# A change to a kernel

A Trainium2 kernel in raw Bass. Each change is traced through the code before it is run; then its result is given, and at the end why.

## The inputs

The reference program's inputs, by name, type and shape:

~~~text
dense_ctx: float32 [2048, 16]
ids: int32 [2048, 32]
tbl_0: float32 [1250, 64]
tbl_1: float32 [1250, 64]
tbl_2: float32 [1250, 64]
tbl_3: float32 [1250, 64]
tbl_4: float32 [125000, 64]
tbl_5: float32 [125000, 64]
tbl_6: float32 [125000, 64]
tbl_7: float32 [1250, 64]
tbl_8: float32 [1250, 64]
tbl_9: float32 [1250, 64]
tbl_10: float32 [12500, 64]
tbl_11: float32 [1250, 64]
tbl_12: float32 [12500, 64]
tbl_13: float32 [1000, 64]
tbl_14: float32 [1000, 64]
tbl_15: float32 [1000, 64]
tbl_16: float32 [12500, 64]
tbl_17: float32 [1250, 64]
tbl_18: float32 [1250, 64]
tbl_19: float32 [1250, 64]
tbl_20: float32 [12500, 64]
tbl_21: float32 [12500, 64]
tbl_22: float32 [1250, 64]
tbl_23: float32 [1000, 64]
tbl_24: float32 [1000, 64]
tbl_25: float32 [1250, 64]
tbl_26: float32 [1000, 64]
tbl_27: float32 [1250, 64]
tbl_28: float32 [12500, 64]
tbl_29: float32 [1000, 64]
tbl_30: float32 [1000, 64]
tbl_31: float32 [1000, 64]
W_top1: float32 [512, 512]
b_top1: float32 [512]
W_top2: float32 [512, 256]
b_top2: float32 [256]
W_top3: float32 [256, 1]
L0_rec_w: float32 [496, 64, 64]
~~~

## The kernel

This version passes the check below.

~~~python
from contextlib import ExitStack
import concourse.bass as bass
import numpy as np
from concourse import mybir
FIELDS, EMBED, BATCH, DENSE = 32, 64, 2048, 16
H1, H2 = 512, 256
P = 128
TB = 512
TILES = BATCH // TB
BLOCKS = TB // P
TWINS = FIELDS // 2
def pair_row(i, j):
    return i * (2 * FIELDS - i - 1) // 2 + j - i - 1
def chunk_order():
    chunks = []
    for i in range(FIELDS - 2, -1, -1):
        chunks += [("twin", i, m) for m in range(i // 2 + 1, TWINS)]
        if i % 4 == 0:
            chunks.append(("odd", i, i // 4))
    return chunks
CHUNKS = chunk_order()
STEP = 4
STEPS = len(CHUNKS) // STEP
UNITS = len(CHUNKS) // 2
SLOTS = 32 // 2
ZBANKS = 4
TWIN_CHUNKS = [c for c in CHUNKS if c[0] == "twin"]
ODD = FIELDS // 4
LAG = 2
WG = 8
WGROUPS = len(TWIN_CHUNKS) // WG
WCOLS = WG * P
MLP = H1 // P + H2 // P + 1
def chunk_pairs(chunk):
    kind, i, m = chunk
    if kind == "twin":
        return [(i, 2 * m), (i, 2 * m + 1)]
    return [(4 * m, 4 * m + 1), (4 * m + 2, 4 * m + 3)]
def z_row(c, half):
    bank, step, group = c // (STEP * SLOTS), c % (STEP * SLOTS) // STEP, c % STEP
    return bank * P + 32 * group + 2 * step + half
def dense_row(d):
    return (ZBANKS - 1) * P + 32 * (d // 4) + 28 + d % 4
def tile_schedule():
    group_end = {}
    seen = 0
    for c, chunk in enumerate(CHUNKS):
        if chunk[0] == "twin":
            seen += 1
            if seen % WG == 0:
                group_end[seen // WG - 1] = c // STEP
    ev = [("W", 0), ("W", 1), ("W", 2), ("T", 0), ("R",), ("Z", ZBANKS - 1), ("T", 1), ("M", 0),
          ("T", 2), ("M", 1)]
    next_t, next_m = 3, 2
    for t in range(STEPS):
        lowest = min(i for _, i, _ in CHUNKS[STEP * t:STEP * t + STEP])
        while next_t < TWINS and lowest <= (35 if next_t <= 6 else 33) - 2 * next_t:
            ev.append(("T", next_t))
            next_t += 1
        ev.append(("S", t))
        ev += [("W", g + 3) for g in range(WGROUPS - 3) if group_end[g] == t]
        if next_m < MLP:
            ev.append(("M", next_m))
            next_m += 1
        if t == MLP:
            ev.append(("D",))
        if t >= SLOTS and (t - LAG) % SLOTS == SLOTS - 1:
            ev.append(("Z", t // SLOTS - 1))
    return ev
SCHEDULE = tile_schedule()
GATHER_RING, MOV_RING, W_RING, RAW_RING, PROD_RING = 8, 6, 4, 3, 6
CHUNK_OF_ODD = {m: c for c, (kind, _, m) in enumerate(CHUNKS) if kind == "odd"}
TWIN_INDEX = {c: n for n, c in enumerate(c for c, x in enumerate(CHUNKS) if x[0] == "twin")}
def last_unit_of_source(i):
    mine = [c for c, (kind, a, m) in enumerate(CHUNKS) if a == i or (kind == "odd" and i == 4 * m + 2)]
    return max(mine) // 2
def last_unit_of_group(g):
    return max(c for c, n in TWIN_INDEX.items() if n // WG == g) // 2
def mov_slot(i):
    return (FIELDS - 2 - i) % MOV_RING
def mov_uses(i):
    slot = mov_slot(i)
    per = len(range(slot, FIELDS - 1, MOV_RING))
    return per, (FIELDS - 2 - i) // MOV_RING + 1
def w_uses(g):
    return len(range(g % W_RING, WGROUPS, W_RING)), g // W_RING + 1
def tower_kernel(nc, ids, tables, dense, w_twin, w_odd, w1, b1, w2, b2, w3, out):
    fp32, f32r, i32 = mybir.dt.float32, mybir.dt.float32r, mybir.dt.int32
    ALU, ACT = mybir.AluOpType, mybir.ActivationFunctionType
    w_split = nc.dram_tensor("w_split", (WGROUPS, P, WCOLS), fp32, kind="Internal").ap()
    with ExitStack() as ctx:
        def sb(name, shape, dt=fp32):
            return ctx.enter_context(nc.sbuf_tensor(name, shape, dt))
        def ps(name, shape):
            return ctx.enter_context(nc.psum_tensor(name, shape, fp32))
        def sem(name):
            return ctx.enter_context(nc.semaphore(name))
        ids_sb = sb("ids_sb", [P, BLOCKS * FIELDS], i32)
        rows = sb("rows", [P, GATHER_RING, BLOCKS, P])
        vT = sb("vT", [P, TWINS, TB])
        v_odd = sb("v_odd", [P, 2, TB])
        halves = sb("halves", [P, 2, 2, TB], f32r)
        mov = sb("mov", [P, MOV_RING, 2, TB], f32r)
        w_raw = sb("w_raw", [P, RAW_RING, WCOLS])
        w_ring = sb("w_ring", [P, W_RING, WCOLS], f32r)
        w_odd_raw = sb("w_odd_raw", [P, ODD, 2, EMBED])
        w_odd_sb = sb("w_odd_sb", [P, ODD, 3, EMBED], f32r)
        prod = sb("prod", [P, PROD_RING, 2, TB])
        sel = sb("sel", [P, SLOTS, 32])
        ident = sb("ident", [P, P])
        z_sb = sb("z_sb", [P, ZBANKS, TB])
        h1_sb = sb("h1_sb", [P, H1 // P, TB])
        h2_sb = sb("h2_sb", [P, H2 // P, TB])
        y_sb = sb("y_sb", [1, TB])
        w1_sb = sb("w1_sb", [P, ZBANKS, H1])
        w2_sb = sb("w2_sb", [P, H1 // P, H2])
        w3_sb = sb("w3_sb", [P, H2 // P])
        b1_sb = sb("b1_sb", [P, H1 // P])
        b2_sb = sb("b2_sb", [P, H2 // P])
        proj = [ps(f"proj{n}", [P, 2, TB]) for n in range(2)]
        z_ps = [ps(f"z_ps{n}", [P, TB]) for n in range(2)]
        turn_ps = ps("turn_ps", [P, TB])
        mlp_ps = ps("mlp_ps", [P, TB])
        s_passed = sem("waits_passed")
        s_ids = sem("ids_loaded")
        s_rows = [sem(f"rows_gathered{n}") for n in range(GATHER_RING)]
        s_ident = sem("ident_made")
        s_sel = sem("sel_made")
        s_par = sem("parameters_loaded")
        s_oraw = sem("w_odd_loaded")
        s_ohi = sem("w_odd_hi")
        s_olo = sem("w_odd_split")
        s_raw = [sem(f"w_raw_loaded{n}") for n in range(RAW_RING)]
        s_whi = sem("w_hi")
        s_wsp = sem("w_split_done")
        s_scr = [sem(f"w_stored{n}") for n in range(W_RING)]
        s_w = [sem(f"w_loaded{n}") for n in range(W_RING)]
        s_turn = sem("turned")
        s_vt = sem("vt_written")
        s_hi = sem("e_hi")
        s_lo = sem("e_lo")
        s_mov = [sem(f"mov_loaded{n}") for n in range(MOV_RING)]
        s_vodd = [sem(f"v_odd_loaded{n}") for n in range(2)]
        s_proj = sem("projected")
        s_prod = sem("multiplied")
        s_red = sem("reduced")
        s_z = sem("z_copied")
        s_dense = sem("dense_loaded")
        s_tower = sem("tower_summed")
        s_act = sem("tower_activated")
        s_out = sem("out_stored")
        block = ctx.enter_context(nc.Block())
        def wait(eng, s, tile, per_tile, count):
            value = tile * per_tile + count
            if not isinstance(tile, int) or value > 0:
                eng.wait_ge(s, value)
            if not isinstance(tile, int) and eng in alone:
                eng.sem_inc(s_passed, 1)
        alone = []
        def over_tiles(eng, body):
            body(0)
            with eng.Fori(1, TILES) as tile:
                body(tile)
        @block.gpsimd
        def _(pool):
            alone.append(pool)
            pool.memset(ident[:, :], 0.0).then_inc(s_ident, 1)
            pool.wait_ge(s_ident, 1)
            pool.affine_select(out=ident[:, :], in_=ident[:, :], compare_op=ALU.not_equal, fill=1.0,
                               base=0, pattern=[[-1, P]], channel_multiplier=1).then_inc(s_ident, 1)
            def body(tile):
                for n in range(GATHER_RING):
                    wait(pool, s_rows[n], tile, 2 * 128, 0)
                pool.dma_start(ids_sb[:, :], ids[tile, :, :]).then_inc(s_ids, 16)
                wait(pool, s_ids, tile, 16, 16)
                for k in range(TWINS):
                    wait(pool, s_turn, tile, TWINS, k - GATHER_RING + 1)
                    for blk in range(BLOCKS):
                        for half in range(2):
                            field = 2 * (TWINS - 1 - k) + half
                            at = blk * FIELDS + field
                            pool.indirect_dma_start(
                                rows[:, k % GATHER_RING, blk, half * EMBED:(half + 1) * EMBED], None,
                                tables[field],
                                bass.IndirectOffsetOnAxis(ap=ids_sb[:, at:at + 1], axis=0),
                            ).then_inc(s_rows[k % GATHER_RING], 16)
            over_tiles(pool, body)
        @block.sync
        def _(sp):
            alone.append(sp)
            def load_raw(g):
                if g >= RAW_RING:
                    sp.wait_ge(s_wsp, g - RAW_RING + 1)
                for half in range(2):
                    sp.dma_start(w_raw[half * EMBED:(half + 1) * EMBED, g % RAW_RING, :],
                                 w_twin[g, :, :]).then_inc(s_raw[g % RAW_RING], 16)
            def store_split(g):
                sp.wait_ge(s_wsp, g + 1)
                sp.dma_start(w_split[g, :, :], w_ring[:, g % W_RING, :].bitcast(fp32)).then_inc(s_scr[g % W_RING], 16)
            def weights(tile, g):
                if isinstance(tile, int):
                    for n in ([0, 1] if g == 0 else [g + 1]):
                        if n < WGROUPS:
                            load_raw(n)
                    if g:
                        store_split(g - 1)
                    return
                before = g - W_RING if g >= W_RING else max(range(g % W_RING, WGROUPS, W_RING))
                wait(sp, s_proj, tile, UNITS, last_unit_of_group(before) + 1 - (UNITS if g < W_RING else 0))
                sp.wait_ge(s_scr[g % W_RING], 16 * w_uses(g)[1])
                sp.dma_start(w_ring[:, g % W_RING, :].bitcast(fp32), w_split[g, :, :]).then_inc(s_w[g % W_RING], 16)
            def sources(tile, k):
                m = TWINS - 1 - k
                wait(sp, s_lo, tile, TWINS, k + 1)
                for i in (2 * m + 1, 2 * m):
                    if i == FIELDS - 1:
                        continue
                    before = i + MOV_RING
                    if before <= FIELDS - 2:
                        wait(sp, s_proj, tile, UNITS, last_unit_of_source(before) + 1)
                    else:
                        before = min(x for x in range(FIELDS - 1) if mov_slot(x) == mov_slot(i))
                        wait(sp, s_proj, tile, UNITS, last_unit_of_source(before) + 1 - UNITS)
                    src = halves[(i % 2) * EMBED:(i % 2 + 1) * EMBED, k % 2, :, :].bitcast(fp32)
                    for half in range(2):
                        sp.dma_start(mov[half * EMBED:(half + 1) * EMBED, mov_slot(i), :, :].bitcast(fp32),
                                     src).then_inc(s_mov[mov_slot(i)], 16)
                if m % 2 == 0:
                    g = m // 2
                    wait(sp, s_vt, tile, TWINS, k + 1)
                    if g + 2 < ODD:
                        wait(sp, s_prod, tile, UNITS, CHUNK_OF_ODD[g + 2] // 2 + 1)
                    else:
                        wait(sp, s_prod, tile, UNITS, CHUNK_OF_ODD[g % 2] // 2 + 1 - UNITS)
                    for half in range(2):
                        sp.dma_start(v_odd[half * EMBED:(half + 1) * EMBED, g % 2, :],
                                     vT[EMBED:P, m + half, :]).then_inc(s_vodd[g % 2], 16)
            def dense_rows(tile):
                wait(sp, s_tower, tile, MLP, H1 // P - MLP)
                for q in range(4):
                    sp.dma_start(z_sb[32 * q + 28:32 * q + 32, ZBANKS - 1, :],
                                 dense[tile, 4 * q:4 * q + 4, :]).then_inc(s_dense, 16)
            def result(tile):
                wait(sp, s_act, tile, MLP, 1)
                sp.dma_start(out[tile - 1, :, :], y_sb[:, :]).then_inc(s_out, 16)
            def body(tile):
                first = isinstance(tile, int)
                for ev in SCHEDULE:
                    if ev[0] == "W":
                        weights(tile, ev[1])
                    elif ev[0] == "T":
                        sources(tile, ev[1])
                    elif ev[0] == "D":
                        dense_rows(tile)
                    elif ev == ("M", MLP - 1) and not first:
                        result(tile)
                if first:
                    store_split(WGROUPS - 1)
            over_tiles(sp, body)
            result(TILES)
            sp.wait_ge(s_out, 16 * TILES + 16)
        @block.scalar
        def _(act):
            for half in range(2):
                act.dma_start(w_odd_raw[half * EMBED:(half + 1) * EMBED, :, :, :], w_odd).then_inc(s_oraw, 16)
            act.dma_start(w1_sb[:, :, :], w1).then_inc(s_par, 16)
            act.dma_start(w2_sb[:, :, :], w2).then_inc(s_par, 16)
            act.dma_start(w3_sb[:, :], w3).then_inc(s_par, 16)
            act.dma_start(b1_sb[:, :], b1).then_inc(s_par, 16)
            act.dma_start(b2_sb[:, :], b2).then_inc(s_par, 16)
            act.sem_inc(s_act, 1)
            act.sem_inc(s_out, 16)
            act.wait_ge(s_oraw, 32)
            act.wait_ge(s_ohi, 1)
            act.activation(w_odd_sb[:, :, 0:3:2, :], w_odd_raw[:, :, :, :], ACT.Copy).then_inc(s_ohi, 1)
            act.wait_ge(s_par, 80)
            def weights_hi(g):
                act.wait_ge(s_raw[g % RAW_RING], 32 * (g // RAW_RING + 1))
                if g >= W_RING:
                    act.wait_ge(s_proj, last_unit_of_group(g - W_RING) + 1)
                    act.wait_ge(s_scr[g % W_RING], 16 * (g // W_RING))
                act.activation(w_ring[:, g % W_RING, :], w_raw[:, g % RAW_RING, :], ACT.Copy).then_inc(s_whi, 1)
            def turned(tile, k):
                m = TWINS - 1 - k
                wait(act, s_turn, tile, TWINS, k + 1)
                if k == 0:
                    wait(act, s_prod, tile, UNITS, 0)
                act.activation(vT[:, m, :], turn_ps[:, :], ACT.Copy).then_inc(s_vt, 1)
                before = m + 2 if k >= 2 else 1 - k
                for i in (2 * before, 2 * before + 1):
                    if i < FIELDS - 1:
                        per, use = mov_uses(i)
                        wait(act, s_mov[mov_slot(i)], tile, 32 * per, 32 * (use if k >= 2 else use - per))
                act.activation(halves[:, k % 2, 0, :], turn_ps[:, :], ACT.Copy).then_inc(s_hi, 1)
            def tower(tile, n, banks):
                mlp_ps = banks[n % len(banks)]
                wait(act, s_tower, tile, MLP, n + 1 - MLP)
                if n < H1 // P:
                    act.activation(h1_sb[:, n, :], mlp_ps[:, :], ACT.Relu,
                                   bias=b1_sb[:, n:n + 1]).then_inc(s_act, 1)
                elif n < MLP - 1:
                    c = n - H1 // P
                    act.activation(h2_sb[:, c, :], mlp_ps[:, :], ACT.Relu,
                                   bias=b2_sb[:, c:c + 1]).then_inc(s_act, 1)
                else:
                    wait(act, s_out, tile, 16, 0)
                    act.activation(y_sb[:, :], mlp_ps[0:1, :], ACT.Copy).then_inc(s_act, 1)
            def z_copy(tile, G):
                wait(act, s_red, tile, STEPS, SLOTS * (G + 1) if G < ZBANKS - 1 else 0)
                if G < ZBANKS - 1:
                    act.activation(z_sb[:, G, :], z_ps[G % 2][:, :], ACT.Copy).then_inc(s_z, 1)
                    return
                for q in range(4):
                    part = slice(32 * q, 32 * q + 28)
                    last = act.activation(z_sb[part, G, :], z_ps[G % 2][part, :], ACT.Copy)
                last.then_inc(s_z, 1)
            def body(tile):
                first = isinstance(tile, int)
                for ev in SCHEDULE:
                    if ev[0] == "W" and first:
                        weights_hi(ev[1])
                    elif ev[0] == "T":
                        turned(tile, ev[1])
                    elif ev[0] == "M" and not first:
                        tower(tile, ev[1], [mlp_ps])
                    elif ev[0] == "Z" and not (first and ev[1] == ZBANKS - 1):
                        z_copy(tile, ev[1])
            over_tiles(act, body)
            z_copy(TILES, ZBANKS - 1)
            for n in range(MLP):
                tower(TILES, n, [mlp_ps, turn_ps])
        @block.vector
        def _(dve):
            dve.memset(w_odd_sb[:, :, :, :].bitcast(fp32), 0.0).then_inc(s_ohi, 1)
            dve.memset(sel[:, :, :], 0.0).then_inc(s_sel, 1)
            dve.wait_ge(s_sel, 1)
            flat = sel[:, :, :].rearrange("p s c -> p (s c)")
            for half in range(2):
                last = 34 * (SLOTS - 1) + half
                dve.memset(flat[half * EMBED:(half + 1) * EMBED, half:last + 1:34], 1.0).then_inc(s_sel, 1)
            dve.wait_ge(s_ohi, 2)
            dve.tensor_tensor(w_odd_sb[EMBED:P, :, 0:3:2, :], w_odd_raw[EMBED:P, :, :, :],
                              w_odd_sb[EMBED:P, :, 0:3:2, :].bitcast(fp32), ALU.subtract).then_inc(s_olo, 1)
            def weights_lo(g):
                dve.wait_ge(s_whi, g + 1)
                dve.tensor_tensor(w_ring[EMBED:P, g % W_RING, :], w_raw[EMBED:P, g % RAW_RING, :],
                                  w_ring[EMBED:P, g % W_RING, :].bitcast(fp32), ALU.subtract).then_inc(s_wsp, 1)
            def lo(tile, k):
                wait(dve, s_vt, tile, TWINS, k + 1)
                wait(dve, s_hi, tile, TWINS, k + 1)
                dve.tensor_tensor(halves[:, k % 2, 1, :], vT[:, TWINS - 1 - k, :],
                                  halves[:, k % 2, 0, :].bitcast(fp32), ALU.subtract).then_inc(s_lo, 1)
            def multiply(tile, u):
                a, b = CHUNKS[2 * u], CHUNKS[2 * u + 1]
                wait(dve, s_proj, tile, UNITS, u + 1)
                before = u - PROD_RING if u >= PROD_RING else max(range(u, UNITS, PROD_RING)) - UNITS
                wait(dve, s_red, tile, STEPS, before // 2 + 1)
                if a[0] == b[0] == "twin" and a[2] < b[2]:
                    dve.tensor_tensor(prod[:, u % PROD_RING, :, :], proj[u % 2][:, :, :],
                                      vT[:, a[2]:b[2] + 1:b[2] - a[2], :], ALU.mult).then_inc(s_prod, 1)
                    return
                for n, (kind, _, m) in enumerate((a, b)):
                    if kind == "odd":
                        wait(dve, s_vodd[m % 2], tile, 32 * ODD // 2, 32 * ((ODD - 1 - m) // 2 + 1))
                    target = vT[:, m, :] if kind == "twin" else v_odd[:, m % 2, :]
                    last = dve.tensor_tensor(prod[:, u % PROD_RING, n, :], proj[u % 2][:, n, :], target, ALU.mult)
                last.then_inc(s_prod, 1)
            def body(tile):
                first = isinstance(tile, int)
                for ev in SCHEDULE:
                    if ev[0] == "W" and first:
                        weights_lo(ev[1])
                    elif ev[0] == "T":
                        lo(tile, ev[1])
                    elif ev[0] == "S":
                        multiply(tile, 2 * ev[1])
                        multiply(tile, 2 * ev[1] + 1)
            over_tiles(dve, body)
        @block.tensor
        def _(pe):
            pe.wait_ge(s_ident, 2)
            pe.wait_ge(s_sel, 3)
            pe.wait_ge(s_olo, 1)
            def turn(tile, k):
                wait(pe, s_rows[k % GATHER_RING], tile, 2 * 128, 128 * (k // GATHER_RING + 1))
                wait(pe, s_hi, tile, TWINS, k)
                for blk in range(BLOCKS):
                    last = pe.transpose(turn_ps[:, blk * P:(blk + 1) * P],
                                        rows[:, k % GATHER_RING, blk, :], ident[:, :])
                last.then_inc(s_turn, 1)
            def weights_ready(tile, g):
                if isinstance(tile, int):
                    pe.wait_ge(s_wsp, g + 1)
                else:
                    per, use = w_uses(g)
                    wait(pe, s_w[g % W_RING], tile, 16 * per, 16 * (use - per))
            def source_ready(tile, i):
                per, use = mov_uses(i)
                wait(pe, s_mov[mov_slot(i)], tile, 32 * per, 32 * use)
            def project(tile, u):
                wait(pe, s_prod, tile, UNITS, u - 1)
                for n in range(2):
                    c = 2 * u + n
                    kind, i, m = CHUNKS[c]
                    if kind == "twin":
                        w = TWIN_INDEX[c]
                        if w % WG == 0:
                            weights_ready(tile, w // WG)
                        if m == i // 2 + 1:
                            source_ready(tile, i)
                        wt = w_ring[:, (w // WG) % W_RING, (w % WG) * P:(w % WG + 1) * P]
                        parts = [(wt, i)]
                    else:
                        if m == ODD - 1:
                            source_ready(tile, i + 2)
                        wo = w_odd_sb[:, m, :, :].rearrange("p a l -> p (a l)")
                        parts = [(wo[:, 0:P], i), (wo[:, EMBED:EMBED + P], i + 2)]
                    passes = [(wt, src, part) for wt, src in parts for part in range(2)]
                    for x, (wt, src, part) in enumerate(passes):
                        last = pe.matmul(proj[u % 2][:, n, :], lhsT=wt, rhs=mov[:, mov_slot(src), part, :],
                                         start=(x == 0), stop=(x == len(passes) - 1))
                last.then_inc(s_proj, 1)
            def reduce(tile, t, ago=0):
                bank, slot = t // SLOTS, t % SLOTS
                wait(pe, s_prod, tile, UNITS, 2 * t + 2 - ago * UNITS)
                if slot == 0:
                    wait(pe, s_z, tile, ZBANKS, bank - 1)
                for q in range(STEP):
                    last = pe.matmul(z_ps[bank % 2][32 * q:32 * q + 32, :], lhsT=sel[:, slot, :],
                                     rhs=prod[:, (2 * t + q // 2) % PROD_RING, q % 2, :],
                                     start=(slot == 0), stop=(slot == SLOTS - 1 or t == STEPS - 1))
                last.then_inc(s_red, 1)
            def last_reductions(tile):
                for t in range(STEPS - LAG, STEPS):
                    reduce(tile, t, ago=1)
            def tower(tile, n, banks):
                mlp_ps = banks[n % len(banks)]
                if len(banks) > 1 and n == H1 // P + H2 // P:
                    wait(pe, s_act, tile, MLP, n + 1 - MLP)
                wait(pe, s_act, tile, MLP, n + 2 - len(banks) - MLP)
                if n == 0:
                    pe.wait_ge(s_par, 80)
                    wait(pe, s_z, tile, ZBANKS, -1)
                if n < H1 // P:
                    for G in range(ZBANKS):
                        if n == 0 and G == ZBANKS - 1:
                            wait(pe, s_z, tile, ZBANKS, 0)
                            wait(pe, s_dense, tile, 64, 0)
                        last = pe.matmul(mlp_ps[:, :], lhsT=w1_sb[:, G, n * P:(n + 1) * P], rhs=z_sb[:, G, :],
                                         start=(G == 0), stop=(G == ZBANKS - 1))
                elif n < MLP - 1:
                    c = n - H1 // P
                    for G in range(H1 // P):
                        if len(banks) > 1 and c == 0:
                            wait(pe, s_act, tile, MLP, G + 2 - MLP)
                        last = pe.matmul(mlp_ps[:, :], lhsT=w2_sb[:, G, c * P:(c + 1) * P], rhs=h1_sb[:, G, :],
                                         start=(G == 0), stop=(G == H1 // P - 1))
                else:
                    for G in range(H2 // P):
                        last = pe.matmul(mlp_ps[0:1, :], lhsT=w3_sb[:, G:G + 1], rhs=h2_sb[:, G, :],
                                         start=(G == 0), stop=(G == H2 // P - 1))
                last.then_inc(s_tower, 1)
            def body(tile):
                first = isinstance(tile, int)
                for ev in SCHEDULE:
                    if ev[0] == "T":
                        turn(tile, ev[1])
                    elif ev[0] == "M" and not first:
                        tower(tile, ev[1], [mlp_ps])
                    elif ev[0] == "S":
                        project(tile, 2 * ev[1])
                        if ev[1] >= LAG:
                            reduce(tile, ev[1] - LAG)
                        project(tile, 2 * ev[1] + 1)
                    elif ev[0] == "R" and not first:
                        last_reductions(tile)
            over_tiles(pe, body)
            last_reductions(TILES)
            for n in range(MLP):
                tower(TILES, n, [mlp_ps, turn_ps])
def kernel(**inputs):
    import concourse.bacc as bacc
    from concourse.bass_utils import run_bass_kernel_spmd
    a = {k: np.asarray(v) for k, v in inputs.items()}
    twin_rows = np.array([[pair_row(*p) for p in chunk_pairs(c)] for c in TWIN_CHUNKS])
    odd_rows = np.array([[pair_row(*p) for p in chunk_pairs(CHUNKS[CHUNK_OF_ODD[g]])] for g in range(ODD)])
    z_rows = np.zeros(ZBANKS * P, np.int64)
    for c, chunk in enumerate(CHUNKS):
        for half, p in enumerate(chunk_pairs(chunk)):
            z_rows[z_row(c, half)] = pair_row(*p)
    for d in range(DENSE):
        z_rows[dense_row(d)] = FIELDS * (FIELDS - 1) // 2 + d
    w = a["L0_rec_w"]
    arrays = {
        "ids": a["ids"].reshape(TILES, BLOCKS, P, FIELDS).transpose(0, 2, 1, 3).reshape(TILES, P, BLOCKS * FIELDS),
        "dense": a["dense_ctx"].reshape(TILES, TB, DENSE).transpose(0, 2, 1),
        "w_twin": w[twin_rows].reshape(WGROUPS, WG, 2, EMBED, EMBED).transpose(0, 3, 1, 2, 4)
                  .reshape(WGROUPS, EMBED, WCOLS),
        "w_odd": w[odd_rows].transpose(2, 0, 1, 3),
        "w1": a["W_top1"][z_rows].reshape(ZBANKS, P, H1).transpose(1, 0, 2),
        "b1": a["b_top1"].reshape(H1 // P, P).T,
        "w2": a["W_top2"].reshape(H1 // P, P, H2).transpose(1, 0, 2),
        "b2": a["b_top2"].reshape(H2 // P, P).T,
        "w3": a["W_top3"].reshape(H2 // P, P).T,
    }
    arrays |= {f"tbl_{f}": a[f"tbl_{f}"] for f in range(FIELDS)}
    arrays = {k: np.ascontiguousarray(v) for k, v in arrays.items()}
    nc = bacc.Bacc("TRN2", target_bir_lowering=False, num_devices=1)
    ap = {k: nc.dram_tensor(k, v.shape, mybir.dt.from_np(v.dtype), kind="ExternalInput").ap()
          for k, v in arrays.items()}
    out = nc.dram_tensor("out", (TILES, 1, TB), mybir.dt.float32, kind="ExternalOutput").ap()
    tower_kernel(nc, ap["ids"], [ap[f"tbl_{f}"] for f in range(FIELDS)], ap["dense"], ap["w_twin"], ap["w_odd"],
                 ap["w1"], ap["b1"], ap["w2"], ap["b2"], ap["w3"], out)
    r = run_bass_kernel_spmd(nc, [arrays], core_ids=[0])
    return r.results[0]["out"].reshape(BATCH, 1)
~~~

## The check

Each version is built for the chip and then run in the instruction-level simulator with its race detector on. The run must end, and the outputs must be finite and agree with the reference within bounds. A version can fail by a data race, a semaphore race, a deadlock, NaN or inf, wrong values, a read of memory that it has not written, or a refusal by the build. The simulator fills memory that was never written with NaN and refuses most reads of bytes that still belong to an earlier tile.

## Change 1, to the kernel above

~~~diff
--- before.py
+++ after.py
@@ -41,7 +41,9 @@
     return bank * P + 32 * group + 2 * step + half
 def dense_row(d):
     return (ZBANKS - 1) * P + 32 * (d // 4) + 28 + d % 4
-def tile_schedule():
+GATHER_RING, MOV_RING, W_RING, RAW_RING, PROD_RING = 8, 6, 8, 3, 6
+def tile_schedule(first):
+    gather, ahead = 3.1, W_RING - 1
     group_end = {}
     seen = 0
     for c, chunk in enumerate(CHUNKS):
@@ -49,16 +51,25 @@
             seen += 1
             if seen % WG == 0:
                 group_end[seen // WG - 1] = c // STEP
-    ev = [("W", 0), ("W", 1), ("W", 2), ("T", 0), ("R",), ("Z", ZBANKS - 1), ("T", 1), ("M", 0),
-          ("T", 2), ("M", 1)]
-    next_t, next_m = 3, 2
+    ev = [("W", g) for g in range(3)]
+    if first:
+        ev += [("T", 0)] + [("W", g) for g in range(3, 5)] + [("T", 1)] + [("W", g) for g in range(5, ahead)]
+        ev += [("T", 2)]
+    else:
+        ev += [("T", 0), ("R",), ("Z", ZBANKS - 1), ("T", 1), ("M", 0), ("T", 2), ("M", 1)]
+        ev += [("W", g) for g in range(3, ahead)]
+    next_t, next_m, clock = 3, 2, 3 * gather + 2
     for t in range(STEPS):
         lowest = min(i for _, i, _ in CHUNKS[STEP * t:STEP * t + STEP])
-        while next_t < TWINS and lowest <= (35 if next_t <= 6 else 33) - 2 * next_t:
+        while next_t < TWINS and (
+                lowest <= 31 - 2 * next_t or clock >= gather * (next_t + 1) + 1 and lowest <= 33 - 2 * next_t
+                if first else lowest <= (35 if next_t <= 6 else 33) - 2 * next_t):
             ev.append(("T", next_t))
+            clock = max(clock, gather * (next_t + 1) + 2)
             next_t += 1
+        clock += 1
         ev.append(("S", t))
-        ev += [("W", g + 3) for g in range(WGROUPS - 3) if group_end[g] == t]
+        ev += [("W", g + ahead) for g in range(WGROUPS - ahead) if group_end[g] == t]
         if next_m < MLP:
             ev.append(("M", next_m))
             next_m += 1
@@ -67,8 +78,6 @@
         if t >= SLOTS and (t - LAG) % SLOTS == SLOTS - 1:
             ev.append(("Z", t // SLOTS - 1))
     return ev
-SCHEDULE = tile_schedule()
-GATHER_RING, MOV_RING, W_RING, RAW_RING, PROD_RING = 8, 6, 4, 3, 6
 CHUNK_OF_ODD = {m: c for c, (kind, _, m) in enumerate(CHUNKS) if kind == "odd"}
 TWIN_INDEX = {c: n for n, c in enumerate(c for c, x in enumerate(CHUNKS) if x[0] == "twin")}
 def last_unit_of_source(i):
@@ -132,7 +141,8 @@
         s_olo = sem("w_odd_split")
         s_raw = [sem(f"w_raw_loaded{n}") for n in range(RAW_RING)]
         s_whi = sem("w_hi")
-        s_wsp = sem("w_split_done")
+        s_wsp = sem("w_split_by_vector")
+        s_wsp2 = sem("w_split_by_gpsimd")
         s_scr = [sem(f"w_stored{n}") for n in range(W_RING)]
         s_w = [sem(f"w_loaded{n}") for n in range(W_RING)]
         s_turn = sem("turned")
@@ -156,6 +166,15 @@
                 eng.wait_ge(s, value)
             if not isinstance(tile, int) and eng in alone:
                 eng.sem_inc(s_passed, 1)
+        def split_done(eng, g):
+            if g < W_RING:
+                eng.wait_ge(s_wsp, g + 1)
+            else:
+                eng.wait_ge(s_wsp2, g - W_RING + 1)
+        def weights_lo(eng, g, done):
+            eng.wait_ge(s_whi, g + 1)
+            eng.tensor_tensor(w_ring[EMBED:P, g % W_RING, :], w_raw[EMBED:P, g % RAW_RING, :],
+                              w_ring[EMBED:P, g % W_RING, :].bitcast(fp32), ALU.subtract).then_inc(done, 1)
         alone = []
         def over_tiles(eng, body):
             body(0)
@@ -184,18 +203,22 @@
                                 tables[field],
                                 bass.IndirectOffsetOnAxis(ap=ids_sb[:, at:at + 1], axis=0),
                             ).then_inc(s_rows[k % GATHER_RING], 16)
+                    if isinstance(tile, int) and k >= GATHER_RING:
+                        upto = WGROUPS if k == TWINS - 1 else W_RING + 2 * (k - GATHER_RING + 1)
+                        for g in range(W_RING + 2 * (k - GATHER_RING), upto):
+                            weights_lo(pool, g, s_wsp2)
             over_tiles(pool, body)
         @block.sync
         def _(sp):
             alone.append(sp)
             def load_raw(g):
                 if g >= RAW_RING:
-                    sp.wait_ge(s_wsp, g - RAW_RING + 1)
+                    split_done(sp, g - RAW_RING)
                 for half in range(2):
                     sp.dma_start(w_raw[half * EMBED:(half + 1) * EMBED, g % RAW_RING, :],
                                  w_twin[g, :, :]).then_inc(s_raw[g % RAW_RING], 16)
             def store_split(g):
-                sp.wait_ge(s_wsp, g + 1)
+                split_done(sp, g)
                 sp.dma_start(w_split[g, :, :], w_ring[:, g % W_RING, :].bitcast(fp32)).then_inc(s_scr[g % W_RING], 16)
             def weights(tile, g):
                 if isinstance(tile, int):
@@ -245,7 +268,7 @@
                 sp.dma_start(out[tile - 1, :, :], y_sb[:, :]).then_inc(s_out, 16)
             def body(tile):
                 first = isinstance(tile, int)
-                for ev in SCHEDULE:
+                for ev in tile_schedule(first):
                     if ev[0] == "W":
                         weights(tile, ev[1])
                     elif ev[0] == "T":
@@ -316,7 +339,7 @@
                 last.then_inc(s_z, 1)
             def body(tile):
                 first = isinstance(tile, int)
-                for ev in SCHEDULE:
+                for ev in tile_schedule(first):
                     if ev[0] == "W" and first:
                         weights_hi(ev[1])
                     elif ev[0] == "T":
@@ -341,10 +364,6 @@
             dve.wait_ge(s_ohi, 2)
             dve.tensor_tensor(w_odd_sb[EMBED:P, :, 0:3:2, :], w_odd_raw[EMBED:P, :, :, :],
                               w_odd_sb[EMBED:P, :, 0:3:2, :].bitcast(fp32), ALU.subtract).then_inc(s_olo, 1)
-            def weights_lo(g):
-                dve.wait_ge(s_whi, g + 1)
-                dve.tensor_tensor(w_ring[EMBED:P, g % W_RING, :], w_raw[EMBED:P, g % RAW_RING, :],
-                                  w_ring[EMBED:P, g % W_RING, :].bitcast(fp32), ALU.subtract).then_inc(s_wsp, 1)
             def lo(tile, k):
                 wait(dve, s_vt, tile, TWINS, k + 1)
                 wait(dve, s_hi, tile, TWINS, k + 1)
@@ -367,9 +386,9 @@
                 last.then_inc(s_prod, 1)
             def body(tile):
                 first = isinstance(tile, int)
-                for ev in SCHEDULE:
-                    if ev[0] == "W" and first:
-                        weights_lo(ev[1])
+                for ev in tile_schedule(first):
+                    if ev[0] == "W" and first and ev[1] < W_RING:
+                        weights_lo(dve, ev[1], s_wsp)
                     elif ev[0] == "T":
                         lo(tile, ev[1])
                     elif ev[0] == "S":
@@ -390,7 +409,7 @@
                 last.then_inc(s_turn, 1)
             def weights_ready(tile, g):
                 if isinstance(tile, int):
-                    pe.wait_ge(s_wsp, g + 1)
+                    split_done(pe, g)
                 else:
                     per, use = w_uses(g)
                     wait(pe, s_w[g % W_RING], tile, 16 * per, 16 * (use - per))
@@ -462,7 +481,7 @@
                 last.then_inc(s_tower, 1)
             def body(tile):
                 first = isinstance(tile, int)
-                for ev in SCHEDULE:
+                for ev in tile_schedule(first):
                     if ev[0] == "T":
                         turn(tile, ev[1])
                     elif ev[0] == "M" and not first:
~~~

### Trace

1. The diff, hunk by hunk.
- `W_RING` goes from 4 to 8: `w_ring`, `s_scr`, `s_w` grow. `tile_schedule(first)` has `ahead = 7`.
- Tile 0 gets its own order of W and T events; W g+7 follows the step that ends group g.
- `SCHEDULE` is removed.
- `s_wsp2` is new.
- `split_done` and a shared `weights_lo(eng, g, done)` are new.
- GpSimd runs `weights_lo` for g ≥ 8 between the gathers of tile 0.
- `load_raw`, `store_split` use `split_done`.
- The sync and scalar bodies use the new schedule.
- VectorE keeps only g < 8.
- `weights_ready` uses `split_done`; the tensor body uses the new schedule.

2. Counts. Twin chunks: source i has 15 − i//2 of them; i = 0..30 gives 2·(15+…+1) + 0 = 240. With 8 odd chunks, 248 chunks, `STEPS` = 62, `UNITS` = 124, `WGROUPS` = 30.

3. Space. `w_ring` grows by 4 × 4 KiB = 16 KiB. Per partition in KiB: ids 0.5, rows 16, vT 32, v_odd 4, halves 8, mov 24, w_raw 12, w_ring 32, w_odd_raw 4, w_odd_sb 6, prod 24, sel 2, ident 0.5, z_sb 8, h1 8, h2 4, y 2, w1 8, w2 4, small ones under 0.1. Sum about 199. The Trainium skill, "SBUF — State Buffer", gives about 208 KiB usable, so 9 KiB stay free.

4. The GpSimd split ranges. k = 8: g 8, 9; k = 9: 10, 11; k = 10: 12, 13; k = 11: 14, 15; k = 14: 20, 21; k = 15: 22..29. Every group from 8 to 29 is split once, in order, so `s_wsp2 ≥ g − 7` names group g. Operands are all SBUF, partitions 64..127, legal for GpSimd.

5. Can GpSimd, blocked in `weights_lo`, hold back a gather that the split itself needs? The queue is in order: after the gathers of k it waits on `s_whi ≥ g + 1`, and gathers of k+1 are issued only afterwards. `weights_hi(g)` for g ≥ 8 waits on `s_proj ≥ last_unit_of_group(g − 8) + 1`, and stands on the scalar queue after every T event placed before ("W", g). `turned(k)` waits on `s_turn ≥ k + 1`, and `turn(k)` waits on `s_rows[k % 8] ≥ 128·(k//8 + 1)`. So a cycle exists if ("T", k+1) comes before ("W", g) for a g that GpSimd splits after gather k.

6. Chunk positions. i=30: none; i=29: c0; i=28: c1, odd c2; i=27: 3–4; 26: 5–6; 25: 7–9; 24: 10–12, odd 13; 23: 14–17; 22: 18–21; 21: 22–26; 20: 27–31, odd 32; 19: 33–38; 18: 39–44; 17: 45–51; 16: 52–58, odd 59; 15: 60–67; 14: 68–75; 13: 76–84; 12: 85–93, odd 94; 11: 95–104; 10: 105–114; 9: 115–125; 8: 126–136, odd 137; 7: 138–149; 6: 150–161; 5: 162–174; 4: 175–187, odd 188; 3: 189–202; 2: 203–216; 1: 217–231; 0: 232–246, odd 247.

7. Group ends (twin index 8g+7). g0: c8, step 2. g1: c17, step 4. g2: c25, step 6. g3: c34, step 8. g4: c42, step 10. g5: c50, step 12. g6: c58, step 14. g7: c67, step 16. g8: step 18. g9: step 20. g10: c91, step 22. g11: c100, step 25. g12: step 27. g13: step 29. g14: c124, step 31. So W8 follows step 4, W9 step 6, W10 step 8, W11 step 10, W13 step 14, W15 step 18, W17 step 22, W19 step 27, W21 step 31.

8. T placement in tile 0. The forced clause puts T n before the first step with a source ≤ 31 − 2n; the early clause needs ≤ 33 − 2n and `clock ≥ 3.1(n+1) + 1`.
- Clock starts at 11.3. T3: step 1 holds i=25, forced; clock 14.4, then 15.4.
- T4: early needs 16.5. Step 2 has 15.4, step 3 holds c14 (i=23), forced; clock 17.5, then 18.5.
- T5: needs 19.6; step 4 has 18.5; step 5 holds c22, forced; clock 20.6, then 21.6.
- T6: needs 22.7 and i ≤ 21; step 6 21.6, step 7 22.6, step 8 placed; clock 23.7, then 24.7.
- T7: needs 25.8; step 9 24.7, step 10 25.7, step 11 placed; clock 26.8, then 27.8.
- T8: needs 28.9 and i ≤ 17; step 12 27.8, step 13 28.8, step 14 29.8 placed; clock 29.9, then 30.9.
- T9: needs 32.0 and i ≤ 15; step 15 30.9, step 16 31.9, step 17 placed; clock 33, then 34.
- T10: needs 35.1, i ≤ 13 from step 19; step 18 34, step 19 35, step 20 placed; clock 36.1.
- T11: i ≤ 11 from step 23, clock ample; placed before step 23.
- T12: i ≤ 9 from step 28. T13: step 34. T14: step 40. T15: step 47.

9. Test of step 5. T9 (step 17) needs W9 (step 6). T10 (step 20) needs W11 (step 10). T11 (step 23) needs W13 (step 14). T12 (28) needs W15 (18). T13 (34) needs W17 (22). T14 (40) needs W19 (27). T15 (47) needs W21 (31). Every W precedes its T; this direction holds no cycle.

10. The other direction: gather k waits on `s_turn ≥ k − 7`, and the splits stand behind it. Split g is needed by TensorE at the first chunk of group g, and by the sync queue in `load_raw(g+3)` at ("W", g+2) and `store_split(g)` at ("W", g+1).
- g8, after gather 8, needs T0 only.
- g10, after gather 9, needs T1. g12 needs T2, g14 T3, g16 T4, g18 T5, g20 T6, g22 T7 (step 11). The sync queue first waits for split 10 at W11 (step 10), for split 22 at W23. All turns come far earlier.
- Split 8 is awaited at W9 after step 6. It needs `weights_hi(8)` at step 4, raw 8 loaded at W7, and `s_scr[0] ≥ 16` from `store_split(0)` at W1. `weights_hi(g)` needs the store of g−8, issued at W(g−7). Available.
- W g follows the end of group g−7, and group g starts about fourteen steps later, so TensorE waits on nothing circular.

11. Prologue on the sync queue: W0..W2, T0, W3, W4, T1, W5, W6, T2. W3 waits split 1 and split 2, made at W1, W2 on VectorE. W6 stores 5 and loads raw 7 after split 4. `sources(k)` for k ≤ 2 uses slots 0..4 with zero or negative `s_proj` waits, skipped. At T3, source 24 waits on `last_unit_of_source(30)` = c2, unit 1, step 0, before step 1. T4: sources 29, 28, step 0. T8 early or forced lies no earlier than in the old schedule (33 − 2n), so mov waits stay satisfiable.

12. Races on `w_ring` and `w_raw`. GpSimd reads both after `s_whi ≥ g + 1`, which follows the `s_raw` wait. `load_raw(g)` overwrites the raw slot after `split_done(g − 3)`, which follows both readers. `weights_hi(g)` overwrites slot g%8 after the projections and the store of g−8. Consecutive GpSimd splits touch different slots. Raw semaphore: the next load on a slot is issued only after the split that follows the scalar wait.

13. Later tiles. `before` for g < 8: slot 5 gives 29, slot 6 gives 22. `w_uses`: slots 0..5 four uses, 6..7 three, matching `s_w` counts. `s_scr` waits of `16·use` are met by tile 0 stores; the reload of slot 5 for g=5 waits `s_scr[5] ≥ 16` only. Does it overwrite the slot while `store_split(29)` still reads it? The wait on `s_proj` does not cover that store, and by then four stores were issued on slot 5. The passing code had the same shape at slot 1, but there too the wait is weak, so the order needs its own line. Store 29 is issued at the end of body 0; the reload of slot 5 comes after T0..T2 and W3, W4 on the same queue. No wait reaches `s_scr[5] ≥ 64` before it. The Trainium skill, "DMA: Bandwidth & Descriptors", states a later descriptor's completion implies an earlier one finished reading on the same queue, which covers this write-after-read only loosely. Stores 24..28 are likewise unawaited. This exposure is no wider than before, and farther apart in time.

14. Weighing. No cycle was found in either direction, counts agree, space fits. The riskiest new access is the GpSimd write to `w_ring[EMBED:P, g % W_RING, :]`, closed by `eng.wait_ge(s_whi, g + 1)` and `split_done`. A residual risk is the f32r output on GpSimd at build and the reload in step 13. The forecast is a pass.

Verdict before the run: it passes the check (chance of passing: 77 in 100).

### Result

The version failed with a data race.

~~~text
RaceCondition: Serialization hazard (Pool instruction with Q7 core 4 reading SBUF partitions 64-79 then Pool instruction with Q7 core 0 reading SBUF partitions 64-79): the earlier instruction completes at semaphore $107 >= 128 and engine Pool has only waited for $107 >= 0 when the current instruction issues; two Q7 cores both reading, or both writing, the same 16 SBUF partitions at the same time can corrupt data and hang the Pool engine (seen on trn2 hardware). Make the Pool engine wait for the earlier instruction's completion before it issues the current one.
Earlier instruction:
I-202 :  PL DMACopy out=[dt.float32@rows_set+3008:[[4096, 128], [1, 64]]] in=[dt.float32@tbl_21_set:[[64, 12500], [1, 64]], dt.int32@ids_sb_set+117:[[128, 128], [1, 1]], R[Pool_last_index_200]] queue=qPoolDynamic mode=Copy oob_is_err=True cce_op=AluOpType.bypass single_packet=False ant_dge_precooked=False  update:S[rows_gathered5]+=16
Current instruction:
I-277 :  PL TensorTensor wait:S[w_hi]>=9 out=[dt.float32r@w_ring_set+524288:[[8192, 64], [1, 1024]]] in=[dt.float32@w_raw_set+198656:[[3072, 64], [1, 1024]], dt.float32@w_ring_set+524288:[[8192, 64], [1, 1024]]] op=AluOpType.subtract  update:S[w_split_by_gpsimd]++1
~~~

## Trying a fix

I-202 is the last gather of k = 5: column 117 is block 3, field 21, and it completes at `s_rows[5]` >= 128. It reads indices on 128 partitions, so core 4 reads 64-79. I-277 is split 8 (`w_hi` >= 9), which change 1 moved to Pool with `weights_lo(pool, g, s_wsp2)` after gather 8. Its operands start at `EMBED`, so core 0 reads 64-79. Pool never waited on `s_rows` there: `s_turn` >= 1 proves only k = 0. The reverse pair has the same slip: a split, then the gathers of k + 1. Pool needs every issued gather complete before the splits, and the last split complete afterwards. Widening the operands to partition 0 would overwrite the high parts, so waits on both sides of the split loop are the repair.

~~~diff
--- before.py
+++ after.py
@@ -206,6 +206,9 @@
                     if isinstance(tile, int) and k >= GATHER_RING:
                         upto = WGROUPS if k == TWINS - 1 else W_RING + 2 * (k - GATHER_RING + 1)
+                        for n in range(GATHER_RING):
+                            pool.wait_ge(s_rows[n], 128 * ((k - n) // GATHER_RING + 1))
                         for g in range(W_RING + 2 * (k - GATHER_RING), upto):
                             weights_lo(pool, g, s_wsp2)
+                        pool.wait_ge(s_wsp2, upto - W_RING)
             over_tiles(pool, body)
         @block.sync
~~~

At k = 8 the counts are 256 for slot 0 and 128 for the rest; at k = 15 all are 256, exactly what has been issued. The closing wait runs from 2 to 22. Both directions are then ordered. The gathers awaited are already issued, and the splits already stood in front of the next gathers, so no new cycle appears. The remaining risks are the float32r output on Pool and the slot reload of step 13, hidden until now. Chance of passing: 82 in 100.

The patched version passed the check.

The run confirms that the two groups of waits satisfy the check; neither was tried alone, and the version was not run on a chip. They order the gathers and the splits both ways, a cure that gives up their overlap on Pool. Beside `s_turn` >= 1, the wait of the split itself, `s_whi` >= 9, implies the turns through T4, so the gathers of k ≤ 4; those of k = 5, which the message names, are the first that neither wait covers. The `s_scr` wait before a reload could still be raised.

## Why change 1 failed

The rule is that two Q7 cores must not both read, or both write, the same 16 partitions at once. It comes from the message, which reports the harm on trn2. The Trainium skill, "GPSIMD Engine Reference", adds that consecutive Pool instructions are no barrier between cores. Before the change, GpSimd had no compute instruction among or after its gathers, since VectorE made every split.

The trace in hindsight. Step 12 closed GpSimd with "Consecutive GpSimd splits touch different slots." On the GpSimd queue it compared splits only with splits; step 4 had stopped at "legal for GpSimd". Step 5 used the gathers only to look for a deadlock; its in-order queue orders the issue of instructions, which is true, but not their completion. No step asked whether gathers were still in flight when a split issued. Step 14 then named the GpSimd write to `w_ring` as the riskiest access and called it closed; the fault lay in the reads of the split beside those of the gathers. The printed loop shows it: `weights_lo` stands directly after eight `indirect_dma_start` calls whose offsets come from `ids_sb[:, at:at + 1]` on all 128 partitions.

Step 13 says "Stores 24..28 are likewise unawaited"; the stores of 22 and 23 are too, since reloads 6 and 7 wait only for 16. Its "no wider than before" is therefore wrong by count: eight stores, 22..29, are unawaited by the reloads, against four, 26..29, in the original kernel. The patched version keeps these weak `s_scr` waits and passes. Within one ring a later packet's write does come after an earlier packet's read, but ring position orders nothing across engines, so by it alone the order holds only where the store and the reload move the same bytes through the same ring. Step 10's "about fourteen steps" spans six groups, about twelve or thirteen steps.

To carry over. When a compute instruction is moved onto GpSimd between indirect DMAs, check whether two different Q7 cores would both read, or both write, the same 16 partitions. Here they do, because the operands of the split start at partition 64 and the offsets of the gathers at partition 0. In that case GpSimd must know the gathers in flight to be complete before the compute instruction, and that instruction to be complete before the next gather, by a wait or an explicit drain, even where the two share no bytes.
